# A change to a kernel

A Trainium2 kernel in raw Bass. Each change is traced through the code before it is run; then its result is given, and at the end why.

## The kernel

This version passes the check below. Parts that the changes do not touch are left out, as marked.

~~~python
from contextlib import ExitStack
import concourse.bass as bass
from concourse import mybir
F32 = mybir.dt.float32
BF16 = mybir.dt.bfloat16
I32 = mybir.dt.int32
ALU = mybir.AluOpType
ACT = mybir.ActivationFunctionType
P = 128
P_ASEM = 0.6
EPS = 1e-5
TOPK = 6
GROUPS = 8
TOPK_GROUPS = 4
RING = 4
ABSENT = -3.0e38
CHOSEN = 3.0e38
BARRED = -1.0e30
def gated_xattn_moe(nc, x, ctx, g_xattn, g_ffn, w_adj, b_adj, w_router, corr_bias, gate_w, up_w, down_w,
                    sh_gate_w, sh_up_w, sh_down_w, out):
    B, N, H = x.shape
    D = ctx.shape[2]
    E, _, M = gate_w.shape
    T = B * N
    J = T // P
    HALVES = N // P
    K = H // P
    M2 = M - P
    SH = sh_gate_w.shape[1] // M
    PER = E // GROUPS
    PAIRS = T * TOPK
    TILES = (PAIRS - E) // P + E
    FULL, REST = TILES // RING, TILES % RING
    ROW = H + E + 1
    REGION = T + P
    IDLE = E * REGION
    GROUP = J // B
    PLACED = [range(0, GROUP), range(GROUP, 2 * GROUP), range(2 * GROUP, J)]
    SUMS = 2
    FIRST = E * 5 // 8
    LATE = 1 + (E - FIRST) // RING
    PAD_TURN = 7
    ACT_PADS = 12
    TABLE_TURN = 6
    UNITS = J * SH
    with ExitStack() as stack:
        def sb(name, shape, dt=F32):
            return stack.enter_context(nc.sbuf_tensor(name, shape, dt))
        def bank(name):
            return stack.enter_context(nc.psum_tensor(name, [P, 512], F32))
        def sem(name):
            return stack.enter_context(nc.semaphore(name))
        rows_dram = nc.dram_tensor("rows_dram", [IDLE + P, ROW], F32, kind="Internal").ap()
        sums_dram = [nc.dram_tensor(f"sum{i}_dram", [T + P, H], F32, kind="Internal").ap() for i in range(SUMS)]
        wgu = sb("wgu", [P, E, K, 2 * M])
        wd0 = sb("wd0", [P, E, H])
        wd1 = sb("wd1", [M2, E, H])
        sgu = sb("sgu", [P, SH, K, 2 * M])
        sd0 = sb("sd0", [P, SH, H])
        sd1 = sb("sd1", [M2, SH, H])
        xs = sb("xs", [P, J, H])
        rows = sb("rows", [P, J, ROW])
        xn = rows[:, :, 0:H]
        comb = rows[:, :, H:H + E]
        xnT = sb("xnT", [P, K, T])
        ctxT = xnT[0:D, 0, :]
        ident = sb("ident", [P, P])
        before = sb("before", [P, P], BF16)
        ones = sb("ones", [P, P], BF16)
        pad_rows = sb("pad_rows", [P, ROW])
        region = sb("region", [P, E])
        region_i = sb("region_i", [P, E], I32)
        part_i = sb("part_i", [P, 1], I32)
        part_f = sb("part_f", [P, 1])
        wij = sb("wij", [D, 2])
        wj_wide = sb("wj_wide", [D, P])
        badj = sb("badj", [P, 1])
        gates = sb("gates", [P, 2])
        tg = sb("tg", [P, 2])
        kx = sb("kx", [P, 2])
        cb = sb("cb", [P, E])
        wr = sb("wr", [P, K, E])
        stats = sb("stats", [P, J, 6])
        mv = sb("mv", [P, J, 2])
        rstd = sb("rstd", [P, J])
        rstd2 = sb("rstd2", [P, J])
        power = sb("power", [P, J])
        xa = sb("xa", [P, J])
        xc = sb("xc", [P, J])
        sib = sb("sib", [P, J])
        scores = sb("scores", [P, J, E])
        gkey = sb("gkey", [P, J, GROUPS + 8 - TOPK_GROUPS])
        gmark = sb("gmark", [P, J, GROUPS + 8 - TOPK_GROUPS])
        best = sb("best", [P, J, 8])
        key = sb("key", [P, J, E + 8 - TOPK])
        mark = sb("mark", [P, J, E + 8 - TOPK])
        chosen = sb("chosen", [P, J, E])
        chosen_b = sb("chosen_b", [P, J, E], BF16)
        cnt_i = sb("cnt_i", [P, 2, E], I32)
        ntile = sb("ntile", [P, E])
        tend = sb("tend", [P, E])
        tbase = sb("tbase", [P, E])
        zero_e = sb("zero_e", [P, E])
        row_i = sb("row_i", [P, J, 8], I32)
        past = sb("past", [P, E])
        cur = sb("cur", [P, E])
        tile_of = sb("tile_of", [P, 2])
        used = sb("used", [P, 1])
        tiles = sb("tiles", [2, P], I32)
        LEAST = -(-(E - REST) // RING) - 1
        round_ends = sb("round_ends", [1, FULL - 2])
        round_ends_i = sb("round_ends_i", [1, FULL - 2], I32)
        round_is = sb("round_is", [1, FULL - 2])
        last_f = sb("last_f", [1, 1])
        last_i = sb("last_i", [1, 1], I32)
        pad_at = sb("pad_at", [1, E], I32)
        idx = sb("idx", [P, RING], I32)
        wt = sb("wt", [P, RING])
        sg = sb("sg", [P, 2, M])
        h = sb("h", [P, 2, M])
        hT = sb("hT", [P, 2, 2, P])
        work = sb("work", [P, 4, H])
        rows_flat = rows[:, :, :].rearrange("p j c -> p (j c)")
        xg = rows_flat[:, 0:RING * ROW].rearrange("p (s c) -> p s c", s=RING)
        xT = rows_flat[:, RING * ROW:RING * ROW + 2 * H].rearrange("p (s k t) -> p s k t", s=2, k=K)
        sums = [w.rearrange("p (j c) -> p j c", c=H) for w in
                (rows_flat[:, 0:J * H], xnT[:, :, :].rearrange("p k t -> p (k t)"))]
        LAST_SUM = (TILES - 1) % SUMS
        ends = [(1 - LAST_SUM, sums[0]), (LAST_SUM, sums[1])]
        ctx_sb = work[:, 0:2, :].rearrange("p a (b d) -> p (a b) d", d=D)
        sig = work[:, 0:4, :]
        y = xnT[:, :, :].rearrange("p k t -> p (k t)")[:, 0:RING * H].rearrange("p (s c) -> p s c", s=RING)
        sfc = comb
        scoresT = hT[0:E, :, :, :].rearrange("p a k t -> p (a k t)")[:, 0:GROUP * P]
        pair = chosen[:, :, :].rearrange("p j e -> p (j e)").rearrange("p (a b) -> p a b", a=4)
        pX = [bank(f"pX{i}") for i in range(2)]
        pG = [bank(f"pG{i}") for i in range(2)]
        pH = [bank(f"pH{i}") for i in range(2)]
        pY = [bank(f"pY{i}") for i in range(2)]
        sj_banks = [pG[0], pG[1], pY[0], pY[1]]
        xn_banks = [pX[0], pX[1], pG[0], pG[1]]
        si_bank, logit_bank, score_bank = pH[0], pH[0], pH[1]
        pos_banks = [pY[0], pY[1], pX[1]]
        count_bank, table_bank = pX[0], pX[1]
        s_xin = [sem(f"s_xin{b}") for b in range(B)]
        s_ctx, s_wadj, s_gates, s_cb, s_wr = (sem(n) for n in ("s_ctx", "s_wadj", "s_gates", "s_cb", "s_wr"))
        s_shw, s_expw = sem("s_shw"), [sem("s_expw0"), sem("s_expw1")]
        s_const, s_clear = sem("s_const"), sem("s_clear")
        s_dve = sem("s_dve")
        s_pool = sem("s_pool")
        s_table = sem("s_table")
        s_tanh, s_ctxT, s_ctxTc, s_wide, s_sj, s_sib = (sem(n) for n in
            ("s_tanh", "s_ctxT", "s_ctxTc", "s_wide", "s_sj", "s_sib"))
        s_var, s_rstd, s_sig, s_x1 = sem("s_var"), sem("s_rstd"), sem("s_sig"), sem("s_x1")
        s_xn, s_xnT, s_xnTc, s_logit, s_scoreT, s_scored, s_score = (sem(n) for n in
            ("s_xn", "s_xnT", "s_xnTc", "s_logit", "s_scoreT", "s_scored", "s_score"))
        s_chosen, s_pos, s_count, s_slot, s_tile_of, s_tableT, s_tiles, s_pad_at = (sem(n) for n in
            ("s_chosen", "s_pos", "s_count", "s_slot", "s_tile_of", "s_tableT", "s_tiles", "s_pad_at"))
        s_pads, s_scat = sem("s_pads"), sem("s_scat")
        s_gu, s_silu, s_h, s_hT, s_hTc, s_y, s_yc = (sem(n) for n in
            ("s_gu", "s_silu", "s_h", "s_hT", "s_hTc", "s_y", "s_yc"))
        s_xT, s_xTc, s_taken = sem("s_xT"), sem("s_xTc"), sem("s_taken")
        s_go, s_passed = sem("s_go"), sem("s_passed")
        s_load = [sem(f"s_load{i}") for i in range(RING)]
        s_add = [sem(f"s_add{i}") for i in range(RING)]
        s_sums = [[sem(f"s_sum{i}_{b}") for b in range(B)] for i in range(SUMS)]
        s_fin, s_out = sem("s_fin"), sem("s_out")
        x_rows = x.rearrange("b (h p) c -> p (b h) c", p=P)
        out_rows = out.rearrange("b (h p) c -> p (b h) c", p=P)
        block = stack.enter_context(nc.Block())
        def load_last(eng):
            return eng.value_load(last_i[0:1, 0:1], min_val=LEAST - 1, max_val=FULL - 2) + 1
        def load_expert_weights(eng, n):
            e = n // 4 * 4
            if n % 4 < 2:
                w, cols = ((gate_w, slice(0, M)), (up_w, slice(M, 2 * M)))[n % 4]
                ins = eng.dma_start(wgu[:, e:e + 4, :, cols].rearrange("p e k m -> p (e k) m"),
                                    w[e:e + 4].rearrange("e (k p) m -> p (e k) m", p=P))
            elif n % 4 == 2:
                ins = eng.dma_start(wd0[:, e:e + 4, :], down_w[e:e + 4, 0:P, :].rearrange("e p c -> p e c"))
            else:
                ins = eng.dma_start(wd1[:, e:e + 4, :], down_w[e:e + 4, P:M, :].rearrange("e p c -> p e c"))
            ins.then_inc(s_expw[0 if e < FIRST else 1], 16)
        @block.sync
        def _(sp):
            sp.dma_start(ctx_sb, ctx.rearrange("b (h p) d -> p (b h) d", p=P)).then_inc(s_ctx, 16)
            for b in range(B):
                sp.dma_start(xs[:, b * HALVES:(b + 1) * HALVES, :],
                             x_rows[:, b * HALVES:(b + 1) * HALVES, :]).then_inc(s_xin[b], 16)
            sp.dma_start(gates[:, 0:1], g_xattn.partition_broadcast(P)).then_inc(s_gates, 16)
            sp.dma_start(gates[:, 1:2], g_ffn.partition_broadcast(P)).then_inc(s_gates, 16)
# ... lines 192 to 200 left out
            for n in range(FIRST):
                load_expert_weights(sp, n)
            sp.wait_ge(s_const, 4)
            sp.dma_start(rows_dram[IDLE:IDLE + P, :], pad_rows[:, :]).then_inc(s_pads, 16)
            sp.wait_ge(s_pad_at, 1)
            with sp.Fori(0, (E - ACT_PADS) // 4) as q:
                for i in range(4):
                    at = sp.value_load(pad_at[0:1, bass.ds(q * 4 + i, 1)], min_val=0, max_val=IDLE - P)
                    sp.dma_start(rows_dram[bass.ds(at, P), :], pad_rows[:, :]).then_inc(s_pads, 16)
            sp.wait_ge(s_tiles, 1)
            last = load_last(sp)
            def row_of(t):
                return sp.value_load(tiles[1:2, bass.ds(t, 1)], min_val=0, max_val=IDLE)
            first_row = row_of(0)
            sp.wait_ge(s_pads, 16 * (E + 1))
            sp.wait_ge(s_scat, 16 * J * TOPK)
            def load(t, s, at=None):
                at = row_of(t) if at is None else at
                sp.dma_start(xg[:, s, :], rows_dram[bass.ds(at, P), :]).then_inc(s_load[s], 16)
            def reload(i, s):
                t = i * RING + s
                sp.wait_ge(s_xT, t - (RING - 1))
                sp.wait_ge(s_taken, t - (RING - 1))
                load(t, s)
            load(0, 0, first_row)
            for s in range(1, RING):
                load(s, s)
            for i in range(1, LATE):
                for s in range(RING):
                    reload(i, s)
                    load_expert_weights(sp, FIRST + (i - 1) * RING + s)
            with sp.Fori(LATE, FULL) as i:
                with sp.If(i < last + 1):
                    for s in range(RING):
                        reload(i, s)
            for s in range(REST):
                reload(last + 1, s)
            sp.wait_ge(s_taken, last * RING + (RING + REST))
            sp.sem_inc(s_passed, 1)
            sp.wait_ge(s_xTc, last * RING + (RING + REST))
            sp.sem_inc(s_passed, 1)
            for i, into in ends:
                for s in range(i, RING, SUMS):
                    sp.wait_ge(s_add[s], (last + (2 if s < REST else 1)) * 16)
                    sp.sem_inc(s_passed, 1)
                for b in range(B):
                    js = slice(b * HALVES, (b + 1) * HALVES)
                    sp.dma_start(into[:, js, :],
                                 sums_dram[i][0:T, :].rearrange("(j p) c -> p j c", p=P)[:, js, :]).then_inc(s_sums[i][b], 16)
            for b in range(B):
                sp.wait_ge(s_fin, b + 1)
                sp.dma_start(out_rows[:, b * HALVES:(b + 1) * HALVES, :],
                             xs[:, b * HALVES:(b + 1) * HALVES, :]).then_inc(s_out, 16)
            sp.wait_ge(s_out, 16 * B)
        @block.gpsimd
        def _(pool):
            made = [0]
            def chain(ins):
                made[0] += 1
                ins.then_inc(s_pool, 1)
                pool.wait_ge(s_pool, made[0])
            chain(pool.memset(ident[:, :], 0.0))
            pool.affine_select(out=ident[:, :], in_=ident[:, :], compare_op=ALU.not_equal, fill=1.0,
                               base=0, pattern=[[-1, P]], channel_multiplier=1).then_inc(s_const, 1)
            pool.memset(power[:, :], -0.5)
            pool.memset(ones[:, :], 1.0).then_inc(s_const, 1)
            chain(pool.memset(before[:, :], 0.0))
            chain(pool.affine_select(out=before[:, :], in_=before[:, :], compare_op=ALU.is_ge, fill=1.0,
                                     base=0, pattern=[[-1, P]], channel_multiplier=1))
            pool.iota(part_i[:, :], pattern=[[0, 1]], base=0, channel_multiplier=1)
            chain(pool.iota(region_i[:, :], pattern=[[REGION, E]], base=1, channel_multiplier=0))
            chain(pool.iota(round_ends_i[:, :], pattern=[[RING, FULL - 2]], base=2 * RING + REST, channel_multiplier=0))
            pool.tensor_copy(round_ends[:, :], round_ends_i[:, :])
            pool.tensor_copy(region[:, :], region_i[:, :])
            pool.tensor_copy(part_f[:, :], part_i[:, :])
            pool.iota(rows[:, :, H + E:ROW].bitcast(I32).rearrange("p j o -> p (j o)"), pattern=[[P, J]], base=0,
                      channel_multiplier=1).then_inc(s_const, 1)
            chain(pool.memset(pad_rows[:, :], 0.0))
            chain(pool.iota(pad_rows[:, H + E:ROW].bitcast(I32), pattern=[[0, 1]], base=T, channel_multiplier=1))
            pool.sem_inc(s_const, 1)
            pool.wait_ge(s_var, 1)
            pool.tensor_tensor(out=rstd[:, :], in0=rstd[:, :], in1=power[:, :], op=ALU.pow).then_inc(s_rstd, 1)
            def second_rstd(b):
                g = slice(b * GROUP, (b + 1) * GROUP)
                pool.wait_ge(s_var, b + 2)
                pool.tensor_tensor(out=rstd2[:, g], in0=rstd2[:, g], in1=power[:, g], op=ALU.pow).then_inc(s_rstd, 1)
            for b in range(2):
                second_rstd(b)
            for i in range(SUMS):
                pool.dma_start(sums_dram[i].rearrange("(j p) c -> p j c", p=P),
                               pad_rows[:, 0:H].unsqueeze(1).to_broadcast([P, J + 1, H])).then_inc(s_clear, 16)
            for j in range(J):
                pool.wait_ge(s_slot, 1 + [j in js for js in PLACED].index(True))
                for k in range(TOPK):
                    pool.indirect_dma_start(rows_dram[:, :], bass.IndirectOffsetOnAxis(ap=row_i[:, j, k:k + 1], axis=0),
                                            rows[:, j, :], None).then_inc(s_scat, 16)
                    if j == 0 and k in (0, 2):
                        second_rstd(2 + k // 2)
            pool.wait_ge(s_tiles, 1)
            pool.wait_ge(s_clear, 16 * SUMS)
            def turn(i, s, first=False):
                t = i * RING + s
                if not first or s >= SUMS:
                    pool.wait_ge(s_add[(s - SUMS) % RING], 16 * i + (16 if s >= SUMS else 0))
                pool.wait_ge(s_yc, t + (J + 1))
                pool.sem_inc(s_go, 1)
                pool.indirect_dma_start(sums_dram[s % SUMS][:, :], bass.IndirectOffsetOnAxis(ap=idx[:, s:s + 1], axis=0),
                                        y[:, s, :], None, compute_op=ALU.add).then_inc(s_add[s], 16)
            for s in range(RING):
                turn(0, s, first=True)
            last = load_last(pool)
            with pool.Fori(1, FULL) as i:
                with pool.If(i < last + 1):
                    for s in range(RING):
                        turn(i, s)
            for s in range(REST):
                turn(last + 1, s)
        @block.scalar
        def _(act):
            for c in range(2):
                act.dma_start(wij[:, c:c + 1], w_adj[:, c * D:(c + 1) * D].rearrange("o d -> d o")).then_inc(s_wadj, 16)
            act.wait_ge(s_wadj, 32)
            nc.scalar.activation(tg[0:D, :], wij[:, :], ACT.Sigmoid).then_inc(s_table, 1)
            act.wait_ge(s_table, 1)
            for c in range(2):
                act.wait_ge(s_ctxT, c + 1)
                nc.scalar.activation(ctxT[:, c * 512:(c + 1) * 512], pX[c][0:D, :], ACT.Copy).then_inc(s_ctxTc, 1)
            act.wait_ge(s_gates, 48)
            nc.scalar.activation(tg[:, :], gates[:, :], ACT.Tanh).then_inc(s_tanh, 1)
            act.wait_ge(s_sib, 1)
            def sigmoid(j):
                nc.scalar.activation(xs[:, j, :], xs[:, j, :], ACT.Identity, scale=xa[:, j:j + 1],
                                     bias=xc[:, j:j + 1]).then_inc(s_sig, 1)
                if j % HALVES == 0:
                    act.wait_ge(s_sj, j // HALVES + 2)
                if j >= 4:
                    act.wait_ge(s_x1, j - 3)
                nc.scalar.activation(sig[:, j % 4, :], sj_banks[j // HALVES][:, 0:N], ACT.Sigmoid,
                                     bias=sib[:, j:j + 1]).then_inc(s_sig, 1)
            def copy_xnT(b):
                for j in range(b * GROUP, (b + 1) * GROUP):
                    act.wait_ge(s_xnT, j + 1)
                    nc.scalar.activation(xnT[:, :, j * P:(j + 1) * P],
                                         xn_banks[j % 4][:, 0:K * P].rearrange("p (k t) -> p k t", k=K),
                                         ACT.Copy).then_inc(s_xnTc, 1)
            def score(b):
                act.wait_ge(s_logit, b + 1)
                nc.scalar.activation(scoresT[:, :], logit_bank[0:E, 0:GROUP * P], ACT.Sigmoid).then_inc(s_scoreT, 1)
            def copy_score(b):
                act.wait_ge(s_scored, b + 1)
                nc.scalar.activation(scores[:, b * GROUP:(b + 1) * GROUP, :].rearrange("p j e -> p (j e)"),
                                     score_bank[:, 0:GROUP * E], ACT.Copy).then_inc(s_score, 1)
# ... lines 353 to 368 left out
            def silu(n, par):
                act.wait_ge(s_gu, n + 1)
                nc.scalar.activation(sg[:, par, :], pG[par][:, 0:M], ACT.Silu).then_inc(s_silu, 1)
            for n in range(UNITS):
                silu(n, n % 2)
                first = E - ACT_PADS + 2 * (n - PAD_TURN)
                for e in range(first, min(first + 2, E)) if n >= PAD_TURN else ():
                    act.wait_ge(s_pad_at, 1)
                    at = act.value_load(pad_at[0:1, e:e + 1], min_val=0, max_val=IDLE - P)
                    act.dma_start(rows_dram[bass.ds(at, P), :], pad_rows[:, :]).then_inc(s_pads, 16)
            def copy_xT(t, par):
                act.wait_ge(s_xT, t + 1)
                nc.scalar.activation(xT[:, par, :, :].rearrange("p k t -> p (k t)"), pX[par][:, 0:K * P],
                                     ACT.Copy).then_inc(s_xTc, 1)
            def scale_y(t, s, reused, i):
                act.wait_ge(s_y, t + (J + 1))
                act.wait_ge(s_taken, t + 1)
                if reused:
                    act.wait_ge(s_add[s], i * 16)
                nc.scalar.activation(y[:, s, :], pY[s % 2][:, 0:H], ACT.Copy, scale=wt[:, s:s + 1]).then_inc(s_yc, 1)
            act.wait_ge(s_tiles, 1)
            copy_xT(0, 0)
            copy_xT(1, 1)
            silu(UNITS, 0)
            def turn(i, s, left=RING, before=2):
                t = i * RING + s
                if left > 2:
                    copy_xT(t + 2, s % 2)
                if left > 1:
                    silu(t + (UNITS + 1), (s + 1) % 2)
                if s:
                    scale_y(t - 1, s - 1, before > 0, i)
                elif before:
                    scale_y(t - 1, RING - 1, before > 1, i - 1)
# ... lines 403 to 414 left out
        def _(pe):
            pe.wait_ge(s_const, 1)
            pe.wait_ge(s_ctx, 16)
            for j in range(J):
# ... lines 419 to 427 left out
            for b in range(B):
                nc.tensor.matmul(sj_banks[b][:, 0:N], wj_wide[:, :],
                                 ctxT[:, b * N:(b + 1) * N], start=True, stop=True).then_inc(s_sj, 1)
            def router(b):
                for j in range(b * GROUP, (b + 1) * GROUP):
# ... lines 433 to 464 left out
            def gate_up(n, par, left, w):
                for k in range(K):
                    ins = nc.tensor.matmul(pG[par][:, 0:2 * M], left(k), w(k), start=(k == 0), stop=(k == K - 1))
                ins.then_inc(s_gu, 1)
            def turn_h(n, par):
                pe.wait_ge(s_h, n + 1)
                nc.tensor.transpose(pH[par][:, 0:P], h[:, par, 0:P], ident[:, :])
                nc.tensor.transpose(pH[par][0:M2, P:2 * P], h[:, par, P:M], ident[:, :]).then_inc(s_hT, 1)
            def down(n, par, bank, w0, w1, start, stop):
                nc.tensor.matmul(bank[:, 0:H], hT[:, par, 0, :], w0, start=start, stop=False)
                ins = nc.tensor.matmul(bank[:, 0:H], hT[0:M2, par, 1, :], w1, start=False, stop=stop)
                if stop:
                    ins.then_inc(s_y, 1)
            def shared_gate_up(n):
                gate_up(n, n % 2, lambda k: xnT[:, k, (n // SH) * P:(n // SH + 1) * P], lambda k: sgu[:, n % SH, k, :])
            def shared_down(n):
                j, part = n // SH, n % SH
                if part == 0 and j >= 2:
                    pe.wait_ge(s_yc, j - 1)
                down(n, n % 2, pY[j % 2], sd0[:, part, :], sd1[:, part, :], part == 0, part == SH - 1)
            def shared_turn(n):
                if n + 1 < UNITS:
                    shared_gate_up(n + 1)
                turn_h(n, n % 2)
                if n:
                    shared_down(n - 1)
            pe.wait_ge(s_wr, 16)
            for b in range(2):
                router(b)
            pe.wait_ge(s_const, 3)
            places(0)
            for b in range(2, B):
# ... lines 497 to 511 left out
            for n in range(TABLE_TURN, UNITS):
                shared_turn(n)
            pe.wait_ge(s_hTc, UNITS)
            shared_down(UNITS - 1)
            pe.wait_ge(s_tiles, 1)
            def transpose_x(s, rounds, par):
                pe.wait_ge(s_load[s], 16 * rounds)
                for k in range(K):
                    ins = nc.tensor.transpose(pX[par][:, k * P:(k + 1) * P], xg[:, s, k * P:(k + 1) * P], ident[:, :])
                ins.then_inc(s_xT, 1)
            def routed_gate_up(t, par, e):
                pe.wait_ge(s_xTc, t + 1)
                gate_up(None, par, lambda k: xT[:, par, k, :], lambda k: wgu[:, bass.ds(e, 1), k, :])
            pe.wait_ge(s_expw[0], 16 * FIRST)
            def look_up(t):
                return pe.value_load(tiles[0:1, bass.ds(t, 1)], min_val=0, max_val=E - 1)
# ... lines 528 to 531 left out
            def routed_down(t, par, e):
                down(t + UNITS, par, pY[par], wd0[:, bass.ds(e, 1), :], wd1[:, bass.ds(e, 1), :], True, True)
            def iteration(i, first=False, tiles=None):
                e = e_next = None
                for s in range(tiles or RING):
# ... lines 537 to 561 left out
            e_last = iteration(last, tiles=RING + REST)
            pe.wait_ge(s_hTc, last * RING + (RING + REST + UNITS))
            pe.wait_ge(s_yc, last * RING + (RING + REST - 2 + J))
            routed_down(last * RING + (RING + REST - 1), (REST - 1) % 2, e_last)
        @block.vector
        def _(dve):
            made = [0]
            V = nc.vector
            def link(ins):
                made[0] += 1
                ins.then_inc(s_dve, 1)
                dve.wait_ge(s_dve, made[0])
            V.memset(gkey[:, :, :], ABSENT)
            V.memset(key[:, :, :], ABSENT)
            V.memset(zero_e[:, :], 0.0)
            dve.wait_ge(s_wadj, 32)
            V.tensor_copy(wj_wide[:, :], wij[:, 1:2].to_broadcast([D, P])).then_inc(s_wide, 1)
            for j in range(J):
                if j % HALVES == 0:
                    dve.wait_ge(s_xin[j // HALVES], 16)
                ins = V.bn_stats(stats[:, j, :], xs[:, j, :])
            link(ins)
            for j in range(J):
                ins = V.bn_aggr(mv[:, j, :], stats[:, j, :])
            link(ins)
            V.tensor_scalar(rstd[:, :], mv[:, :, 1], EPS, None, ALU.add).then_inc(s_var, 1)
            dve.wait_ge(s_tanh, 1)
            V.tensor_scalar(kx[:, 0:1], tg[:, 0:1], 1.0 - P_ASEM, None, ALU.mult)
            link(V.tensor_scalar(kx[:, 1:2], tg[:, 0:1], P_ASEM, None, ALU.mult))
            dve.wait_ge(s_rstd, 1)
            link(V.tensor_scalar(xa[:, :], rstd[:, :], kx[:, 0:1], None, ALU.mult))
            link(V.scalar_tensor_tensor(xc[:, :], mv[:, :, 0], -1.0, xa[:, :], op0=ALU.mult, op1=ALU.mult))
            link(V.tensor_scalar(xa[:, :], xa[:, :], 1.0, None, ALU.add))
            dve.wait_ge(s_gates, 48)
            dve.wait_ge(s_sj, 1)
            V.tensor_scalar(sib[:, :], si_bank[:, 0:J], badj[:, 0:1], None, ALU.add).then_inc(s_sib, 1)
            def norm_group(b):
                dve.wait_ge(s_rstd, b + 2)
                for j in range(b * GROUP, (b + 1) * GROUP):
                    V.tensor_scalar(xn[:, j, :], xs[:, j, :], mv[:, j, 0:1], rstd2[:, j:j + 1],
                                    ALU.subtract, ALU.mult).then_inc(s_xn, 1)
            def mix_group(b):
                for j in range(b * GROUP, (b + 1) * GROUP):
                    dve.wait_ge(s_sig, 2 * j + 2)
                    V.scalar_tensor_tensor(xs[:, j, :], sig[:, j % 4, :], kx[:, 1:2], xs[:, j, :],
                                           op0=ALU.mult, op1=ALU.add).then_inc(s_x1, 1)
            def measure_group(b):
                js = range(b * GROUP, (b + 1) * GROUP)
                dve.wait_ge(s_x1, js.stop)
                for j in js:
                    ins = V.bn_stats(stats[:, j, :], xs[:, j, :])
                link(ins)
                for j in js:
                    ins = V.bn_aggr(mv[:, j, :], stats[:, j, :])
                link(ins)
                V.tensor_scalar(rstd2[:, js.start:js.stop], mv[:, js.start:js.stop, 1], EPS, None, ALU.add).then_inc(s_var, 1)
            mix_group(0)
            measure_group(0)
# ... lines 620 to 622 left out
            norm_group(1)
            dve.wait_ge(s_cb, 16)
            dve.wait_ge(s_const, 4)
            def choose(js, marks, keys, n, top):
                for j in js:
                    ins = V.max(best[:, j, :], keys[:, j, 0:n])
                link(ins)
                link(V.memset(best[:, js.start:js.stop, top:8], ABSENT))
                for j in js:
                    ins = V.match_replace(out=marks[:, j, :], in_to_replace=best[:, j, :], in_values=keys[:, j, :],
                                          imm_value=CHOSEN)
                link(ins)
            def choose_groups(b):
                js = PLACED[b]
                many = len(js)
                g = slice(js.start, js.stop)
                dve.wait_ge(s_score, js.stop // GROUP)
                link(V.tensor_tensor(sfc[:, g, :], scores[:, g, :],
                                     cb[:, :].unsqueeze(1).to_broadcast([P, many, E]), ALU.add))
# ... lines 642 to 651 left out
                link(V.tensor_tensor(c, c, f, ALU.max))
                link(V.tensor_tensor(gkey[:, g, 0:GROUPS], a, c, ALU.add))
                choose(js, gmark, gkey, GROUPS, TOPK_GROUPS)
            def choose_experts(b):
                js = PLACED[b]
                g = slice(js.start, js.stop)
                link(V.tensor_scalar(gmark[:, g, 0:GROUPS], gmark[:, g, 0:GROUPS], CHOSEN, BARRED, ALU.is_lt, ALU.mult))
                for j in js:
                    ins = V.tensor_tensor(key[:, j, 0:E].rearrange("p (g e) -> p g e", e=PER),
                                          sfc[:, j, :].rearrange("p (g e) -> p g e", e=PER),
                                          gmark[:, j, 0:GROUPS].unsqueeze(2).to_broadcast([P, GROUPS, PER]), ALU.add)
                link(ins)
                choose(js, mark, key, E, TOPK)
                V.tensor_scalar(chosen_b[:, g, :], mark[:, g, 0:E], CHOSEN, None, ALU.is_equal).then_inc(s_chosen, 1)
                link(V.tensor_scalar(chosen[:, g, :], mark[:, g, 0:E], CHOSEN, None, ALU.is_equal))
                V.scalar_tensor_tensor(comb[:, g, :], scores[:, g, :], tg[:, 1:2], chosen[:, g, :],
                                       op0=ALU.mult, op1=ALU.mult)
            def choose_rows(b):
                js = PLACED[b]
                many = len(js)
                g = slice(js.start, js.stop)
                dve.wait_ge(s_pos, b + 1)
                link(V.tensor_tensor(mark[:, g, 0:E], pos_banks[b][:, 0:many * E].rearrange("p (j e) -> p j e", e=E),
                                     region[:, :].unsqueeze(1).to_broadcast([P, many, E]), ALU.add))
                link(V.tensor_tensor(mark[:, g, 0:E], mark[:, g, 0:E], chosen[:, g, :], ALU.mult))
                for j in js:
                    ins = V.max(best[:, j, :], mark[:, j, 0:E])
                link(ins)
                V.tensor_scalar(row_i[:, g, :], best[:, g, :], -1.0, None, ALU.add).then_inc(s_slot, 1)
            def gate(n, par):
                dve.wait_ge(s_silu, n + 1)
                V.tensor_tensor(h[:, par, :], sg[:, par, :], pG[par][:, M:2 * M], ALU.mult).then_inc(s_h, 1)
            def copy_hT(n, par):
                dve.wait_ge(s_hT, n + 1)
                V.tensor_copy(hT[:, par, 0, :], pH[par][:, 0:P])
                V.tensor_copy(hT[0:M2, par, 1, :], pH[par][0:M2, P:2 * P]).then_inc(s_hTc, 1)
            def shared_out(j):
                dve.wait_ge(s_y, j + 1)
                V.scalar_tensor_tensor(xs[:, j, :], pY[j % 2][:, 0:H], tg[:, 1:2], xs[:, j, :],
                                       op0=ALU.mult, op1=ALU.add).then_inc(s_yc, 1)
            def shared_turn(n):
                copy_hT(n, n % 2)
                if n + 1 < UNITS:
                    gate(n + 1, (n + 1) % 2)
                if n >= SH + 1 and (n - 1) % SH == 0:
                    shared_out((n - 1) // SH - 1)
# ... lines 698 to 715 left out
            choose_rows(2)
            dve.wait_ge(s_count, 1)
            link(V.tensor_copy(ntile[:, :], count_bank[:, 0:E]))
            V.scalar_tensor_tensor(pad_at[0:1, :], ntile[0:1, :], -1.0, region[0:1, :],
                                   op0=ALU.add, op1=ALU.add).then_inc(s_pad_at, 1)
            for n in range(3, TABLE_TURN - 2):
                shared_turn(n)
# ... lines 723 to 736 left out
            link(V.tensor_scalar(tile_of[:, 0:1], tile_of[:, 0:1], float(E - 1), None, ALU.min))
            link(V.scalar_tensor_tensor(tbase[:, :], tbase[:, :], -float(P), region[:, :], op0=ALU.mult, op1=ALU.add))
            link(V.tensor_tensor(cur[:, :], cur[:, :], tbase[:, :], ALU.mult))
            link(V.reduce_sum(tile_of[:, 1:2], cur[:, :], axis=mybir.AxisListType.X))
            link(V.tensor_scalar(part_f[:, :], part_f[:, :], float(P), -float(IDLE + 1), ALU.mult, ALU.add))
            link(V.scalar_tensor_tensor(tile_of[:, 1:2], used[:, :], part_f[:, 0:1], tile_of[:, 1:2],
                                        op0=ALU.mult, op1=ALU.add))
            V.tensor_scalar(tile_of[:, 1:2], tile_of[:, 1:2], float(IDLE), None, ALU.add).then_inc(s_tile_of, 1)
            for n in range(TABLE_TURN - 1, TABLE_TURN + 1):
                shared_turn(n)
            dve.wait_ge(s_tableT, 1)
            V.tensor_copy(tiles[:, :], table_bank[0:2, 0:P]).then_inc(s_tiles, 1)
            dve.wait_ge(s_tiles, 1)
            for n in range(TABLE_TURN + 1, UNITS):
                shared_turn(n)
            shared_out(J - 1)
            def take(t, s, rounds, used=True):
                e = dve.value_load(tiles[0:1, bass.ds(t, 1)], min_val=0, max_val=E - 1)
                dve.wait_ge(s_load[s], 16 * rounds)
                V.tensor_copy(wt[:, s:s + 1], xg[:, s, bass.ds(e + H, 1)])
                if used:
                    dve.wait_ge(s_add[s], 16 * rounds - 16)
                V.tensor_copy(idx[:, s:s + 1], xg[:, s, H + E:ROW].bitcast(I32)).then_inc(s_taken, 1)
            take(0, 0, 1, used=False)
            gate(UNITS, 0)
            def turn(i, s, left=RING, first=False):
                t = i * RING + s
                copy_hT(t + UNITS, s % 2)
                if left > 1:
                    gate(t + (UNITS + 1), (s + 1) % 2)
                if left > 1:
                    take(t + 1, (s + 1) % RING, i + (s + 1) // RING + 1, used=not first or s + 1 >= RING)
            for s in range(RING):
                turn(0, s, first=True)
            last = load_last(dve)
            with dve.Fori(1, FULL - 1) as i:
                with dve.If(i < last):
                    for s in range(RING):
                        turn(i, s)
            for n in range(RING + REST):
                turn(last + n // RING, n % RING, RING + REST - n)
            for i, routed in ends:
                for b in range(B):
                    js = slice(b * HALVES, (b + 1) * HALVES)
                    dve.wait_ge(s_sums[i][b], 16)
                    ins = V.tensor_tensor(xs[:, js, :], xs[:, js, :], routed[:, js, :], ALU.add)
                    if i == LAST_SUM:
                        ins.then_inc(s_fin, 1)
                if i != LAST_SUM:
                    link(ins)
_INS = ['x', 'ctx_512', 'g_xattn', 'g_ffn', 'L0_xattn_W', 'L0_xattn_b', 'L0_ffn_w_router', 'L0_ffn_corr_bias',
        'L0_ffn_gate_w', 'L0_ffn_up_w', 'L0_ffn_down_w', 'L0_ffn_sh_gate_w', 'L0_ffn_sh_up_w', 'L0_ffn_sh_down_w']
_OUTS = [((4, 256, 256), 'float32')]
def kernel(**inputs):
    import numpy as _np
    import concourse.bacc as _bacc
    from concourse import mybir as _mybir
    from concourse.bass_utils import run_bass_kernel_spmd as _run
    nc = _bacc.Bacc("TRN2", target_bir_lowering=False, num_devices=1)
    arrays, args = {}, []
    for name in _INS:
        a = _np.ascontiguousarray(inputs[name])
        arrays[f"in_{name}_dram"] = a
        args.append(nc.dram_tensor(f"in_{name}_dram", a.shape, _mybir.dt.from_np(a.dtype), kind="ExternalInput").ap())
    for i, (shape, dtype) in enumerate(_OUTS):
        dt = _mybir.dt.from_np(_np.dtype(dtype))
        args.append(nc.dram_tensor(f"out_{i}_dram", shape, dt, kind="ExternalOutput").ap())
    gated_xattn_moe(nc, *args)
    r = _run(nc, [arrays], core_ids=[0])
    got = tuple(r.results[0][f"out_{i}_dram"] for i in range(len(_OUTS)))
    return got[0]
~~~

## The check

Each version is built for the chip and then run in the instruction-level simulator with its race detector on. The run must end, and the outputs must be finite and agree with the reference within bounds. A version can fail by a data race, a semaphore race, a deadlock, NaN or inf, wrong values, a read of memory that it has not written, or a refusal by the build. The simulator fills memory that was never written with NaN and refuses most reads of bytes that still belong to an earlier tile.

## Change 1, to the kernel above

~~~diff
--- before.py
+++ after.py
@@ -31,12 +31,12 @@
     PAIRS = T * TOPK
     TILES = (PAIRS - E) // P + E
     FULL, REST = TILES // RING, TILES % RING
-    ROW = H + E + 1
+    ROW = H + 2 * E
     REGION = T + P
     IDLE = E * REGION
     GROUP = J // B
     PLACED = [range(0, GROUP), range(GROUP, 2 * GROUP), range(2 * GROUP, J)]
-    SUMS = 2
+    SPARE = T * (TOPK + 1)
     FIRST = E * 5 // 8
     LATE = 1 + (E - FIRST) // RING
     PAD_TURN = 7
@@ -51,10 +51,11 @@
         def sem(name):
             return stack.enter_context(nc.semaphore(name))
         rows_dram = nc.dram_tensor("rows_dram", [IDLE + P, ROW], F32, kind="Internal").ap()
-        sums_dram = [nc.dram_tensor(f"sum{i}_dram", [T + P, H], F32, kind="Internal").ap() for i in range(SUMS)]
+        picks_dram = nc.dram_tensor("picks_dram", [SPARE + E * P, H], F32, kind="Internal").ap()
         wgu = sb("wgu", [P, E, K, 2 * M])
         wd0 = sb("wd0", [P, E, H])
-        wd1 = sb("wd1", [M2, E, H])
+        wd1_all = sb("wd1_all", [P, E, H])
+        wd1 = wd1_all[0:M2, :, :]
         sgu = sb("sgu", [P, SH, K, 2 * M])
         sd0 = sb("sd0", [P, SH, H])
         sd1 = sb("sd1", [M2, SH, H])
@@ -89,12 +90,15 @@
         xc = sb("xc", [P, J])
         sib = sb("sib", [P, J])
         scores = sb("scores", [P, J, E])
+        nth = scores
         gkey = sb("gkey", [P, J, GROUPS + 8 - TOPK_GROUPS])
         gmark = sb("gmark", [P, J, GROUPS + 8 - TOPK_GROUPS])
         best = sb("best", [P, J, 8])
         key = sb("key", [P, J, E + 8 - TOPK])
         mark = sb("mark", [P, J, E + 8 - TOPK])
         chosen = sb("chosen", [P, J, E])
+        pick_base = sb("pick_base", [P, J])
+        pick_base_i = sb("pick_base_i", [P, J], I32)
         chosen_b = sb("chosen_b", [P, J, E], BF16)
         cnt_i = sb("cnt_i", [P, 2, E], I32)
         ntile = sb("ntile", [P, E])
@@ -119,14 +123,12 @@
         sg = sb("sg", [P, 2, M])
         h = sb("h", [P, 2, M])
         hT = sb("hT", [P, 2, 2, P])
-        work = sb("work", [P, 4, H])
+        work = wd1_all[:, E - 4:E, :]
         rows_flat = rows[:, :, :].rearrange("p j c -> p (j c)")
         xg = rows_flat[:, 0:RING * ROW].rearrange("p (s c) -> p s c", s=RING)
         xT = rows_flat[:, RING * ROW:RING * ROW + 2 * H].rearrange("p (s k t) -> p s k t", s=2, k=K)
-        sums = [w.rearrange("p (j c) -> p j c", c=H) for w in
-                (rows_flat[:, 0:J * H], xnT[:, :, :].rearrange("p k t -> p (k t)"))]
-        LAST_SUM = (TILES - 1) % SUMS
-        ends = [(1 - LAST_SUM, sums[0]), (LAST_SUM, sums[1])]
+        picks = wgu[:, :, :, :].rearrange("p e k m -> p (e k m)")[:, 0:TOPK * J * H].rearrange(
+            "p (r j c) -> p r j c", r=TOPK, j=J)
         ctx_sb = work[:, 0:2, :].rearrange("p a (b d) -> p (a b) d", d=D)
         sig = work[:, 0:4, :]
         y = xnT[:, :, :].rearrange("p k t -> p (k t)")[:, 0:RING * H].rearrange("p (s c) -> p s c", s=RING)
@@ -145,7 +147,7 @@
         s_xin = [sem(f"s_xin{b}") for b in range(B)]
         s_ctx, s_wadj, s_gates, s_cb, s_wr = (sem(n) for n in ("s_ctx", "s_wadj", "s_gates", "s_cb", "s_wr"))
         s_shw, s_expw = sem("s_shw"), [sem("s_expw0"), sem("s_expw1")]
-        s_const, s_clear = sem("s_const"), sem("s_clear")
+        s_const = sem("s_const")
         s_dve = sem("s_dve")
         s_pool = sem("s_pool")
         s_table = sem("s_table")
@@ -163,7 +165,7 @@
         s_go, s_passed = sem("s_go"), sem("s_passed")
         s_load = [sem(f"s_load{i}") for i in range(RING)]
         s_add = [sem(f"s_add{i}") for i in range(RING)]
-        s_sums = [[sem(f"s_sum{i}_{b}") for b in range(B)] for i in range(SUMS)]
+        s_picks = [sem(f"s_pick{r}") for r in range(TOPK)]
         s_fin, s_out = sem("s_fin"), sem("s_out")
         x_rows = x.rearrange("b (h p) c -> p (b h) c", p=P)
         out_rows = out.rearrange("b (h p) c -> p (b h) c", p=P)
@@ -235,18 +237,14 @@
                         reload(i, s)
             for s in range(REST):
                 reload(last + 1, s)
-            sp.wait_ge(s_taken, last * RING + (RING + REST))
+            sp.wait_ge(s_gu, last * RING + (RING + REST + UNITS))
             sp.sem_inc(s_passed, 1)
-            sp.wait_ge(s_xTc, last * RING + (RING + REST))
-            sp.sem_inc(s_passed, 1)
-            for i, into in ends:
-                for s in range(i, RING, SUMS):
-                    sp.wait_ge(s_add[s], (last + (2 if s < REST else 1)) * 16)
-                    sp.sem_inc(s_passed, 1)
-                for b in range(B):
-                    js = slice(b * HALVES, (b + 1) * HALVES)
-                    sp.dma_start(into[:, js, :],
-                                 sums_dram[i][0:T, :].rearrange("(j p) c -> p j c", p=P)[:, js, :]).then_inc(s_sums[i][b], 16)
+            for s in range(RING):
+                sp.wait_ge(s_add[s], (last + (2 if s < REST else 1)) * 16)
+                sp.sem_inc(s_passed, 1)
+            for r in range(TOPK):
+                sp.dma_start(picks[:, r, :, :],
+                             picks_dram[(r + 1) * T:(r + 2) * T, :].rearrange("(j p) c -> p j c", p=P)).then_inc(s_picks[r], 16)
             for b in range(B):
                 sp.wait_ge(s_fin, b + 1)
                 sp.dma_start(out_rows[:, b * HALVES:(b + 1) * HALVES, :],
@@ -273,10 +271,13 @@
             pool.tensor_copy(round_ends[:, :], round_ends_i[:, :])
             pool.tensor_copy(region[:, :], region_i[:, :])
             pool.tensor_copy(part_f[:, :], part_i[:, :])
-            pool.iota(rows[:, :, H + E:ROW].bitcast(I32).rearrange("p j o -> p (j o)"), pattern=[[P, J]], base=0,
-                      channel_multiplier=1).then_inc(s_const, 1)
+            for js in PLACED:
+                ins = pool.iota(pick_base_i[:, js.start:js.stop], pattern=[[P - TOPK * T, len(js)]],
+                                base=js.start * P, channel_multiplier=1)
+            chain(ins)
+            pool.tensor_copy(pick_base[:, :], pick_base_i[:, :]).then_inc(s_const, 1)
             chain(pool.memset(pad_rows[:, :], 0.0))
-            chain(pool.iota(pad_rows[:, H + E:ROW].bitcast(I32), pattern=[[0, 1]], base=T, channel_multiplier=1))
+            chain(pool.iota(pad_rows[:, H + E:ROW].bitcast(I32), pattern=[[P, E]], base=SPARE, channel_multiplier=1))
             pool.sem_inc(s_const, 1)
             pool.wait_ge(s_var, 1)
             pool.tensor_tensor(out=rstd[:, :], in0=rstd[:, :], in1=power[:, :], op=ALU.pow).then_inc(s_rstd, 1)
@@ -286,9 +287,6 @@
                 pool.tensor_tensor(out=rstd2[:, g], in0=rstd2[:, g], in1=power[:, g], op=ALU.pow).then_inc(s_rstd, 1)
             for b in range(2):
                 second_rstd(b)
-            for i in range(SUMS):
-                pool.dma_start(sums_dram[i].rearrange("(j p) c -> p j c", p=P),
-                               pad_rows[:, 0:H].unsqueeze(1).to_broadcast([P, J + 1, H])).then_inc(s_clear, 16)
             for j in range(J):
                 pool.wait_ge(s_slot, 1 + [j in js for js in PLACED].index(True))
                 for k in range(TOPK):
@@ -297,17 +295,14 @@
                     if j == 0 and k in (0, 2):
                         second_rstd(2 + k // 2)
             pool.wait_ge(s_tiles, 1)
-            pool.wait_ge(s_clear, 16 * SUMS)
-            def turn(i, s, first=False):
+            def turn(i, s):
                 t = i * RING + s
-                if not first or s >= SUMS:
-                    pool.wait_ge(s_add[(s - SUMS) % RING], 16 * i + (16 if s >= SUMS else 0))
                 pool.wait_ge(s_yc, t + (J + 1))
                 pool.sem_inc(s_go, 1)
-                pool.indirect_dma_start(sums_dram[s % SUMS][:, :], bass.IndirectOffsetOnAxis(ap=idx[:, s:s + 1], axis=0),
-                                        y[:, s, :], None, compute_op=ALU.add).then_inc(s_add[s], 16)
+                pool.indirect_dma_start(picks_dram[:, :], bass.IndirectOffsetOnAxis(ap=idx[:, s:s + 1], axis=0),
+                                        y[:, s, :], None).then_inc(s_add[s], 16)
             for s in range(RING):
-                turn(0, s, first=True)
+                turn(0, s)
             last = load_last(pool)
             with pool.Fori(1, FULL) as i:
                 with pool.If(i < last + 1):
@@ -664,8 +659,12 @@
                 choose(js, mark, key, E, TOPK)
                 V.tensor_scalar(chosen_b[:, g, :], mark[:, g, 0:E], CHOSEN, None, ALU.is_equal).then_inc(s_chosen, 1)
                 link(V.tensor_scalar(chosen[:, g, :], mark[:, g, 0:E], CHOSEN, None, ALU.is_equal))
-                V.scalar_tensor_tensor(comb[:, g, :], scores[:, g, :], tg[:, 1:2], chosen[:, g, :],
-                                       op0=ALU.mult, op1=ALU.mult)
+                link(V.scalar_tensor_tensor(comb[:, g, :], scores[:, g, :], tg[:, 1:2], chosen[:, g, :],
+                                            op0=ALU.mult, op1=ALU.mult))
+                link(V.tensor_tensor_scan(nth[:, g, :].rearrange("p j e -> p (j e)"), chosen[:, g, :].rearrange("p j e -> p (j e)"),
+                                          zero_e[:, 0:1].to_broadcast([P, len(js) * E]), 0.0, ALU.add, ALU.add))
+                V.scalar_tensor_tensor(rows[:, g, H + E:ROW].bitcast(I32), nth[:, g, :], float(T),
+                                       pick_base[:, g].unsqueeze(2).to_broadcast([P, len(js), E]), op0=ALU.mult, op1=ALU.add)
             def choose_rows(b):
                 js = PLACED[b]
                 many = len(js)
@@ -756,7 +755,7 @@
                 V.tensor_copy(wt[:, s:s + 1], xg[:, s, bass.ds(e + H, 1)])
                 if used:
                     dve.wait_ge(s_add[s], 16 * rounds - 16)
-                V.tensor_copy(idx[:, s:s + 1], xg[:, s, H + E:ROW].bitcast(I32)).then_inc(s_taken, 1)
+                V.tensor_copy(idx[:, s:s + 1], xg[:, s, bass.ds(e + (H + E), 1)].bitcast(I32)).then_inc(s_taken, 1)
             take(0, 0, 1, used=False)
             gate(UNITS, 0)
             def turn(i, s, left=RING, first=False):
@@ -775,15 +774,13 @@
                         turn(i, s)
             for n in range(RING + REST):
                 turn(last + n // RING, n % RING, RING + REST - n)
-            for i, routed in ends:
-                for b in range(B):
-                    js = slice(b * HALVES, (b + 1) * HALVES)
-                    dve.wait_ge(s_sums[i][b], 16)
-                    ins = V.tensor_tensor(xs[:, js, :], xs[:, js, :], routed[:, js, :], ALU.add)
-                    if i == LAST_SUM:
-                        ins.then_inc(s_fin, 1)
-                if i != LAST_SUM:
-                    link(ins)
+            for r in range(TOPK - 1):
+                dve.wait_ge(s_picks[r], 16)
+                link(V.tensor_tensor(xs[:, :, :], xs[:, :, :], picks[:, r, :, :], ALU.add))
+            dve.wait_ge(s_picks[TOPK - 1], 16)
+            for b in range(B):
+                js = slice(b * HALVES, (b + 1) * HALVES)
+                V.tensor_tensor(xs[:, js, :], xs[:, js, :], picks[:, TOPK - 1, js, :], ALU.add).then_inc(s_fin, 1)
 _INS = ['x', 'ctx_512', 'g_xattn', 'g_ffn', 'L0_xattn_W', 'L0_xattn_b', 'L0_ffn_w_router', 'L0_ffn_corr_bias',
         'L0_ffn_gate_w', 'L0_ffn_up_w', 'L0_ffn_down_w', 'L0_ffn_sh_gate_w', 'L0_ffn_sh_up_w', 'L0_ffn_sh_down_w']
 _OUTS = [((4, 256, 256), 'float32')]
~~~

### Trace

1. Hunks in order.
   - `ROW` goes from H+E+1 to H+2E. `SUMS` goes and `SPARE = T*(TOPK+1)` comes. `picks_dram` of SPARE+E*P rows replaces the two sums.
   - `wd1` becomes a view of `wd1_all`. `nth` aliases `scores`. `pick_base` and `pick_base_i` are new.
   - `work` moves into `wd1_all[:, E-4:E, :]`. `picks` lies over `wgu`.
   - `s_clear` and `s_sums` go, and `s_picks` comes.
   - The sp tail waits on `s_gu` and `s_add`, then loads six picks.
   - Pool makes `pick_base` and per-expert pad indices. The clears go. `turn` becomes a plain scatter without the wait on an older `s_add`.
   - `choose_experts` gains a link, a scan and an int32 write. `take` reads the index from column e+H+E. The final adds run over six picks.

2. Sizes. T=1024, J=8, H=256, K=2, and `PLACED` is 0-1, 2-3, 4-7. E is not printed. The 128-column tile table and the SBUF size point to E=32, which is used below: TILES = 6112//128+32 = 79, FULL=19, REST=3, FIRST=20, LATE=4. `rows` grows by 31 floats for each of 8 j, about 1 KiB, and `pad_rows` by 124 bytes. `work` frees 4 KiB, and `wd1_all` costs what `wd1` did per partition. Space shrinks.

3. Views. `xg` takes 4*320=1280 floats and `xT` 512 more, 1792 of 2560. `picks` needs 6*8*256=12288 floats. `wgu` holds 32*2*2M = 128M floats, and M>128 gives more than 16384. It fits.

4. Does `work` collide with expert weights? Only the `wd1` load with e=28 touches it. That is n=31, issued at i=3, s=3, after `reload` waits `s_taken` >= 12. DVE takes come after `mix_group`, whose reads of `sig` are covered by `dve.wait_ge(s_x1, js.stop)`. ACT's writes of `sig` precede those reads through `s_sig`. PE's reads of `ctx_sb` precede `s_ctxT`, which ACT awaits. The early loads reach e=16 only. Closed.

5. Is the pick index right? The scan runs over (j e) of a group from 0, so at j = start+m the r-th choice (1..6) has nth = 6m+r. `pick_base` = start*P + m*(P-6T) + p. The result is (6m+r)T + (start+m)P + p - 6mT = rT + token. First trip m=0, r=1: T+token. Last m=3, r=6: 24*1024 + 512 + 3*(-6016) + p = 7040+p = 6T+896+p, which is j=7. Every product is below 2^24, so fp32 is exact. The loads read (r+1)T to (r+2)T for r=0..5, so all rows read are written, given six choices per token.

6. DVE neighbours. `comb` reads `scores` and is now linked before the scan overwrites them as `nth`. The scan is linked before the int32 write. The group's `scores` are not needed after that. `zero_e` is set at the start, with many links between. `pick_base` is complete before `s_const` reaches 4, which DVE awaits. All operands are in SBUF and start at partition 0, so no quadrants mismatch. The int32 write precedes later linked DVE instructions and `s_slot`, which Pool awaits before scattering.

7. Pool setup. The three iotas fill disjoint columns, with a `chain` before the copy. Each core reads its own partitions, so the cross-core warning does not apply. `s_const` still receives four increments: ident, ones, `pick_base`, pad. The pad iota writes SPARE + 128e + p in column e, and its maximum is within SPARE+E*P.

8. Tail. With L=last, tiles run: 4(L+1)+3. `s_add` per slot is L+2 for s<3 and L+1 for s=3, matching the waits. `s_gu` = UNITS+4L+7 means that every matmul reading `wgu` has ended before `picks` overwrites it. The loads no longer touch `rows` or `xnT`, so the removed `s_taken` and `s_xTc` waits have nothing to protect. The five full adds are linked, and each of the last four raises `s_fin` in order. `xs` is safe.

9. Per-slot reuse. `take` waits `s_add[s]` before rewriting `idx`, and `scale_y` does so before `y`. `wt` for t+4 is written after `s_load`, whose load waited `s_taken` only; that order is as it was and unaffected. Pool's `s_yc` wait covers `idx`, because ACT waited `s_taken` first.

10. What did the removed wait order? Formerly a turn awaited the DMA of two turns before, which shared its sum. Now tiles t and t+4 are ordered through `take`, while tiles 1 to 3 apart are not. Could two such tiles write one row? Token rows are unique by pick and token. Pads of different experts differ by 128e. Only an expert's final tile reads pads, because the pads start at its count. Inside one tile the pads are p=0,1,..., so they are distinct.

11. What about idle tiles? `tile_of[:, 0:1]` is clamped with `float(E - 1)`, and idle tiles take base IDLE, where sp stored all of `pad_rows`. So an idle tile is handled as e=31, and its idx is SPARE+31*128+p for all 128 p. Expert 31's own final tile, unless it is full, uses SPARE+31*128+q for q from 0. These are the same rows of `picks_dram`.

12. Do idle tiles run? The count run has the form 4m+3 and covers the used tiles. With 64 used, 67 run: tiles 64, 65 and 66 are idle and tile 63 belongs to expert 31. Slots 3, 0, 1 and 2 hold them, so no `s_add` wait joins them. Pool issues 63, then 64 after `s_yc` alone, while 63's write may be in flight. Only used = 3 mod 4, or one idle tile with a full last tile of expert 31, escapes. The rounding lines are partly left out, but `round_ends` with base 2*RING+REST and step RING agrees with this.

13. Does the queue order them? The Trainium skill's DMA page says that two DMAs through the same engine or queue are not ordered in their writes, and that the completion semaphore is the ordering a kernel has. Two unordered writes to the same DRAM rows are therefore a data race. Both store zeros (weight 0) and nobody reads those rows, so values stay right. Whether the detector follows the rows of an indirect write is the remaining uncertainty.

14. Remaining: the dynamic one-column slice with bitcast in `take` is 4-byte to 4-byte at an aligned column. `s_go` and `s_passed` have no visible waiter. No deadlock appears.

15. Weighing. Values, bounds and counts close. The one fault is the write-write overlap of idle tiles with each other and with expert 31's padded tile, dependent on the used-tile count but likely. The forecast is a data race on `picks_dram`. A pass remains possible if no two such tiles meet or the detector does not see them.

Verdict before the run: it fails with a data race (chance of passing: 46 in 100).

### Result

The version passed the check. It also gave the right result on a Trainium2 chip.

## Why change 1 passed

A near version failed with a data race:

~~~text
RaceCondition: Single-core race (core 0)
WRITE(scores) without proper synchronization with prior op READ(scores) which is DVE instruction #71, but this WRITE is only synchronized with DVE instructions through #70.
Prior Instruction I-2908 : DVE TensorScalarPtr wait:S[s_dve]>=25 out=[dt.float32@rows_set+256:[[2560, 128], [320, 2], [1, 32]]] in=[dt.float32@scores_set:[[256, 128], [1, 64]], dt.float32@tg_set+1:[[2, 128], [1, 1]], dt.float32@chosen_set:[[256, 128], [1, 64]]] op0=AluOpType.mult reverse0=False op1=AluOpType.mult reverse1=False apply_transpose=False is_tensor_scalar_addr=False is_scalar_tensor_tensor=True is_tensor_tensor_scan=False negate_second_output=False 
[cut]
~~~

From that version to this one (the hunks that bear on the fault; 4 others are left out):

~~~diff
--- before.py
+++ after.py
@@ -660,6 +660,6 @@
                 V.tensor_scalar(chosen_b[:, g, :], mark[:, g, 0:E], CHOSEN, None, ALU.is_equal).then_inc(s_chosen, 1)
                 link(V.tensor_scalar(chosen[:, g, :], mark[:, g, 0:E], CHOSEN, None, ALU.is_equal))
-                V.scalar_tensor_tensor(comb[:, g, :], scores[:, g, :], tg[:, 1:2], chosen[:, g, :],
-                                       op0=ALU.mult, op1=ALU.mult)
+                link(V.scalar_tensor_tensor(comb[:, g, :], scores[:, g, :], tg[:, 1:2], chosen[:, g, :],
+                                            op0=ALU.mult, op1=ALU.mult))
                 link(V.tensor_tensor_scan(nth[:, g, :].rearrange("p j e -> p (j e)"), chosen[:, g, :].rearrange("p j e -> p (j e)"),
                                           zero_e[:, 0:1].to_broadcast([P, len(js) * E]), 0.0, ALU.add, ALU.add))
~~~

`nth = scores` makes the new scan overwrite the router scores in place. The easiest break is in `choose_experts`: the `comb` instruction reads `scores[:, g, :]`, and the next instruction, `V.tensor_tensor_scan(nth[:, g, :]...`, writes the same bytes.

In this version the `comb` instruction is wrapped in `link(...)`, so it increments `s_dve` and DVE waits on that value before the scan.

The near version left it bare. Its message names the pair's read: a TensorScalarPtr with output `rows_set+256`, blocks `[320, 2], [1, 32]`, and input `scores_set` of 64 elements. That is group 0, two j of 32 experts. The WRITE(scores) was synchronized only through DVE instruction #70, while the read is #71. The writer's id is cut; by the code it is likely the scan.

The deciding rule comes from the message: the checker wants proper synchronization even for a write after a read on one engine, here DVE. The Vector page measures only the read-after-write case as stale, so harm from the near version on a chip is not run.

Before the change nothing overwrote `scores` on DVE after `comb`, so the bare instruction was safe. The pick arithmetic also holds: r*T + token, at most below 7*1024, which is where `SPARE` begins.

The trace in hindsight. Step 6 closed the decisive place correctly. The forecast was lost in steps 12, 13 and 15, which put an overlap of pad rows above it. "With 64 used, 67 run" is a chosen example: no printed line gives the used-tile count. Step 13 also left open whether the checker follows the rows of an indirect write.

The overlap is real on the printed lines when an idle tile runs beside another tile that writes expert 31's spare rows, and the passing version keeps it. Whether the run met such a pair is not shown. Step 13's own facts made it harmless to results: zero weights, and the loads stop at `(r + 2) * T`, which is at most `SPARE`. Before the change, `turn` waited on the `s_add` of two tiles earlier, and neighbouring tiles used different sum tables.

Step 9 closed `wt` with "as it was and unaffected". The load did not wait on `s_taken` only: `reload` also waits on `s_xT`. Neither wait orders ACT's earlier read of `wt`. In the printed turns `s_silu` does: DVE's `gate` waits on it just before `take`, and ACT issues that `silu` after the `scale_y` of four tiles earlier. The loops that call ACT's `turn` are left out.

To carry over. When a new name aliases a buffer that is still read, check that a wait or an explicit drain covers the last reader before the first write, even on the same engine. Keep an overlap that depends on a runtime count which no printed line gives ranked as possible only.
